# A change to a kernel

A Trainium2 kernel in raw Bass. Each change is traced through the code before it is run; then its result is given, and at the end why.

## The inputs

The reference program's inputs, by name, type and shape:

~~~text
L0_attn_a_x: float32 [8, 1024, 256]
L0_attn_a_Wqkv: float32 [256, 768]
L0_attn_a_bqkv: float32 [768]
L0_attn_a_Wout: float32 [256, 256]
L0_attn_a_bout: float32 [256]
L0_attn_a_Wgate: float32 [256, 256]
L0_attn_a_bgate: float32 [256]
L0_attn_a_pos_bias: float32 [40, 16]
L0_attn_b_W1: float32 [256, 768]
L0_attn_b_b1: float32 [768]
L0_attn_b_W2: float32 [256, 256]
L0_attn_b_b2: float32 [256]
L0_ffn_gate_w: float32 [32, 256]
L0_ffn_gate_b: float32 [32]
L0_ffn_w1: float32 [32, 257, 1024]
L0_ffn_w2: float32 [32, 1025, 256]
~~~

## The kernel

This version passes the check below. Parts that the changes do not touch are left out, as marked.

~~~python
from contextlib import ExitStack
import concourse.bass as bass
from concourse import mybir
P = 128
F32 = mybir.dt.float32
BF16 = mybir.dt.bfloat16
ALU = mybir.AluOpType
ACT = mybir.ActivationFunctionType
AX = mybir.AxisListType
B, N, D = 8, 1024, 256
NT = N // P
KD = D // P
H, HD = 16, 16
G, HG = 4, 4
PARTS = 3
PART_PAIRS = ((0, 0), (1, 1), (2, 0), (0, 1), (1, 0), (0, 2))
QK_ROWS = len(PART_PAIRS) * HD
ALL_ROWS = QK_ROWS + PARTS
NE, HE, TOPK = 32, 1024, 8
EPS = 1e-5
NEG = -1e30
LOWEST = -3e38
# ... lines 23 to 35 left out
    first, second = count(1), count(2)
# ... lines 37 to 46 left out
def layer_norm_stats(dve, act_sem, dve_sem, stats, mv, std, rstd):
    done = 0
    for t in range(B * NT):
        dve.bn_aggr(mv[:, t, :], stats[:, t, :]).then_inc(dve_sem, 1)
    done += B * NT
    dve.wait_ge(dve_sem, done)
    dve.tensor_scalar(std[:, :], mv[:, :, 1], EPS, None, ALU.add).then_inc(dve_sem, 1)
    done += 1
    dve.wait_ge(act_sem, 1)
    dve.reciprocal(rstd[:, :], std[:, :]).then_inc(dve_sem, 1)
    return done
STATS_STEPS = B * NT + 1
# ... lines 59 to 99 left out
        for n, step in enumerate(steps):
# ... lines 101 to 105 left out
    first = [("z", 0, 0), ("zt", 0, 0), ("z", 0, 1), ("zt", 0, 1)] + projection("q", 0, 0) + projection("k", 0, 0)
# ... lines 107 to 110 left out
    seq = []
# ... lines 112 to 137 left out
    for step in seq:
        out.append(step)
        if step[0] in "qk":
            out += waiting
            waiting = division(*step)
        elif waiting and (step[0] in ("S", "mx", "v", "zt", "ot") or step[0] == "PV" and step[4] in (3, 7)):
# ... lines 144 to 151 left out
def band_attention(nc, x, x_sb, stats, ident, w, scratch):
    BY_TOKEN, BY_RESIDUE = 4, 3
    seq = band_schedule()
# ... lines 155 to 159 left out
        for step in seq:
            if step[0] in kinds:
                total[name] = nth[name, step] = total.get(name, 0) + 1
    for step in seq:
# ... lines 164 to 170 left out
    def before(b, g, back=1):
        n = b * G + g - back
        return divmod(n, G) if n >= 0 else None
    with ExitStack() as ctx:
        sb = lambda name, shape, dt=F32: ctx.enter_context(nc.sbuf_tensor("a_" + name, shape, dt))
        sem = lambda name: ctx.enter_context(nc.semaphore("a_" + name))
        wqk = sb("wqk", [P, 2, KD, H, HD])
        wv = sb("wv", [P, KD, D])
        wout = sb("wout", [P, KD, D])
        wgate = sb("wgate", [P, KD, D])
        bqk = sb("bqk", [P, 2, 2])
        row_home = sb("row_home", [AT_ROWS + HG * PARTS, 2, N], BF16)
        bias_rows = row_home[0:PARTS, 0, 0:3 * D].rearrange("a (n d) -> a n d", n=3)
        ones_rows = row_home[0:PARTS, 1, 0:P]
        neg_rows = row_home[AT_ROWS:AT_ROWS + HG * PARTS, :, :]
        ident16 = sb("ident16", [P, P], BF16)
# ... lines 187 to 191 left out
        mv = sb("mv", [P, B * NT, 2])
        rstd = sb("rstd", [P, B * NT])
        std = sb("std", [P, B * NT])
        V_BIAS, GATE_BIAS, OUT_BIAS = range(3)
# ... lines 196 to 218 left out
        outT_ps = ctx.enter_context(nc.psum_tensor("a_outT_ps", [P, N], F32))
        x_loaded = [sem(f"x_loaded{n}") for n in range(B // 2)]
        norm_steps, std_ready, bias_in = sem("norm_steps"), sem("std_ready"), sem("bias_in")
# ... lines 222 to 226 left out
        with ExitStack() as setup:
            ssb = lambda name, shape, dt=F32: setup.enter_context(nc.sbuf_tensor("a_" + name, shape, dt))
            ssem = lambda name: setup.enter_context(nc.semaphore("a_" + name))
# ... lines 230 to 232 left out
            row = ssb("row", [1, 3, D])
            row_parts = ssb("row_parts", [1, PARTS, 3, D], BF16)
            picked = ssb("picked", [P, 8, 2])
            weights_in, rows_in, ident_made, line_steps, lines_moved, row_steps = (
                ssem(n) for n in ("weights_in", "rows_in", "ident_made", "line_steps", "lines_moved", "row_steps"))
            n_loads = 2 * KD + 4 + 3
            n_lines = 4 + 1 + len(NEAR) + 2 * len(FAR)
            with nc.Block() as block:
                @block.sync
                def _(sp):
                    def quarter(n):
                        sp.dma_start(x_sb[:, 2 * n * NT:2 * (n + 1) * NT, :],
                                     x[2 * n:2 * n + 2].rearrange("b (i p) d -> p (b i) d", p=P)).then_inc(x_loaded[n], 16)
                    quarter(0)
                    with nc.allow_non_contiguous_dma(reason="heads' weights and biases, loaded once"):
                        for m in range(2):
                            for kd in range(KD):
                                sp.dma_start(wqk[:, m, kd, :, :], w["qkv"][kd * P:(kd + 1) * P, m * D:(m + 1) * D].rearrange(
                                    "p (h d) -> p h d", d=HD)).then_inc(weights_in, 16)
                            for half in range(2):
                                lo = m * D + half * P
                                sp.dma_start(bqk[:, m, half:half + 1], w["bqkv"][lo:lo + P].rearrange("(p a) -> p a", a=1)
                                             ).then_inc(weights_in, 16)
                    sp.dma_start(wv[:, :, :], w["qkv"][:, 2 * D:3 * D].rearrange("(k p) n -> p k n", p=P)).then_inc(weights_in, 16)
                    sp.dma_start(wout[:, :, :], w["out"].rearrange("(k p) n -> p k n", p=P)).then_inc(weights_in, 16)
                    sp.dma_start(wgate[:, :, :], w["gate"].rearrange("(k p) n -> p k n", p=P)).then_inc(weights_in, 16)
                    for n, line in enumerate((w["bqkv"][2 * D:3 * D], w["bgate"], w["bout"])):
                        sp.dma_start(row[:, n, :], line.rearrange("(a n) -> a n", a=1)).then_inc(rows_in, 16)
                    for n in range(1, B // 2):
                        quarter(n)
                    sp.wait_ge(row_steps, 6)
                    sp.dma_start(bias_rows[:, :, :], row_parts[0:1, :, :, :]).then_inc(rows_in, 16)
                    sp.wait_ge(weights_in, 16 * n_loads)
                    sp.wait_ge(rows_in, 64)
                @block.gpsimd
                def _(pool):
                    pool.memset(ident[:, :], 0.0).then_inc(ident_made, 1)
                    pool.memset(ident16[:, :], 0.0).then_inc(ident_made, 1)
                    pool.wait_ge(ident_made, 2)
                    for eye in (ident, ident16):
                        pool.affine_select(out=eye[:, :], in_=eye[:, :], compare_op=ALU.not_equal, fill=1.0, base=0,
                                           pattern=[[-1, P]], channel_multiplier=1).then_inc(ident_made, 1)
                    pool.memset(ones_rows[:, :], 1.0)
                    pool.memset(v_near[:, :, :, :], 0.0)
                    pool.memset(v_far[:, :, :], 0.0)
                    pool.memset(v_stage[:, :, :, :], 1.0).then_inc(ident_made, 1)
                    pool.wait_ge(ident_made, 5)
                    for stack in k_near + k_far:
                        pool.memset(stack[QK_ROWS:ALL_ROWS, :, :], 1.0)
                @block.scalar
                def _(act):
                    with nc.allow_non_contiguous_dma(reason="640 biases, transposed"):
                        act.dma_start(pos[:, :], w["pos_bias"].rearrange("o h -> h o")).then_inc(lines_moved, 16)
                    act.wait_ge(line_steps, n_lines)
                    for kind, (rows, line) in enumerate(((BLK, LINE_N), (RES, LINE_F))):
                        for lines, name in ((line_k, "line_k"), (line_q, "line_q")):
                            act.dma_start(scratch[f"{name}{kind}"].ap(), lines[kind][:, :].unsqueeze(1).to_broadcast([H, rows, line])
                                          ).then_inc(lines_moved, 16)
                    act.wait_ge(lines_moved, 80)
                    for kind, (rows, line) in enumerate(((BLK, LINE_N), (RES, LINE_F))):
                        for tile, name in ((bias_k[:, :, kind, :], "line_k"), (bias_q[kind][:, :, :], "line_q")):
                            windows = bass.AP(scratch[f"{name}{kind}"].ap().tensor, rows - 1, [[line - 1, rows], [rows * line, H], [1, 64]])
                            for lo in range(0, P, rows):
                                act.dma_start(tile[lo:lo + rows, :, :], windows).then_inc(bias_in, 16)
                    act.wait_ge(norm_steps, 2 * NT + 1)
                    act.activation(std[:, 0:2 * NT], std[:, 0:2 * NT], ACT.Sqrt).then_inc(std_ready, 1)
# ... lines 299 to 349 left out
        filled, taken_dve, taken_act = (sem(n) for n in ("filled", "taken_dve", "taken_act"))
# ... lines 351 to 366 left out
        with nc.Block() as block:
# ... lines 368 to 447 left out
            def _(pe):
# ... lines 449 to 459 left out
                def products(dst, rows, h, left, right, ahead, start):
                    for blk in range(N // BLK):
                        i, c = divmod(blk, 4)
                        lo = BLK * blk - (0 if ahead else BLK)
                        first, last = max(lo, 0), min(lo + 64, N)
# ... lines 465 to 473 left out
                def quarter(dst, kind, b, part, n):
# ... lines 475 to 479 left out
                    weights, bias = {"v": (wv, V_BIAS), "gate": (wgate, GATE_BIAS), "op": (wout, OUT_BIAS)}[kind]
                    to = dst[:, n * D:(n + 1) * D]
                    for kd in range(KD):
                        tokens = flatT[:, (n * KD + kd) * P:(n * KD + kd + 1) * P] if kind == "op" else \
# ... lines 484 to 780 left out
DEPTH = 3
# ... lines 782 to 785 left out
def dense_schedule():
    def projections(b, half):
        out = []
        for which in "qk":
            out += [(which, b, half)] + [(step, b, half, which) for step in ("part0", "rest1", "part1", "part2", "spill")]
        return out
    def tokens(b):
        return [step for i4 in range(2) for step in (("z", b, i4), ("zt", b, i4))]
    def values(b):
        return [("v", b, i4) for i4 in range(2)]
    def beat_units(kind, b, g):
        return [(kind, b, g, u, h) for u in range(UNITS) for h in range(HG if u < 4 else HG // 2)]
    def maxima(b, g):
        out = [[] for _ in range(BEATS)]
        units = beat_units("mx", b, g)
        for n, step in enumerate(units):
            out[n * (BEATS - 5) // len(units)].append(step)
        out[BEATS - 5].append(("mred", b, g))
        out[BEATS - 3] += [("mt", b, g), ("mrow", b, g)]
        return out
# ... lines 806 to 816 left out
    def others(b, g):
        out = [[] for _ in range(BEATS)]
        def put(steps, first, every=1):
# ... lines 820 to 823 left out
        elif b:
            put(outputs(b - 1), 4)
            put([("stats", b - 1, i4) for i4 in range(2)], 14)
        if b < B - 1:
            if g == 0:
                put(tokens(b + 1), 10)
            if g in (1, 3):
                put(projections(b + 1, g // 2), 5)
# ... lines 832 to 840 stand in the diff
            ahead, after = divmod(b * G + g + 2, G), divmod(b * G + g + 1, G)
            beside = others(b, g)
            tops = maxima(*after) if after[0] < B else [[]] * BEATS
            if ahead[0] < B:
                seq.append(("stack",) + ahead)
            for n, step in enumerate(beat_units("S", b, g)):
# ... lines 847 to 850 left out
                for _ in range((h > 0) if u < 4 else 1 + h):
                    if left:
                        seq.append(left.pop(0))
                        if seq[-1][3] == UNITS - 1:
                            seq.append(("ote",) + seq[-1][1:3])
                seq += tops[n] + beside[n]
# ... lines 857 to 862 stand in the diff
    BY_ACT = ("S", "zt", "v", "at")
    nth, total = {}, {}
    for name, kinds in {"filled": BY_DVE + BY_ACT, "taken_dve": BY_DVE, "taken_act": BY_ACT, "qk": ("q", "k"), **{kind: (kind,) for kind in (
            "S", "PV", "ote", "z", "mred", "part0", "rest1", "part1", "part2", "mrow")}}.items():
        for step in seq:
            if step[0] in kinds:
                total[name] = nth[name, step] = total.get(name, 0) + 1
    for step in seq:
# ... lines 871 to 876 left out
    def before(b, g, back=1):
# ... lines 878 to 881 left out
    last_pieces = {}
# ... lines 883 to 960 stand in the diff
        parts = [sb(f"parts{m}", [P, PARTS, N], BF16) for m in range(2)]
        q_stack = [sb(f"q_stack{n}", [ALL_ROWS, HG, N], BF16) for n in range(DEPTH)]
        k_stack = [sb(f"k_stack{n}", [ALL_ROWS, HG, N], BF16) for n in range(DEPTH)]
        v1 = [sb(f"v1_{n}", [P, NT, H, HD + 1]) for n in range(2)]
        probs = [sb(f"probs{n}", [P, N]) for n in range(2 * HG)]
        tops = sb("tops", [P, HG, 4 * NT + NT // 2])
        neg_off = sb("neg_off", [P, HG, NT])
        neg_max = sb("neg_max", [P, HG, NT])
        neg_parts = sb("neg_parts", [P, PARTS, HG, NT], BF16)
        neg_rows = sb("neg_rows", [PARTS * HG * NT, P], BF16)
        outT = sb("outT", [P, N])
        recip = sb("recip", [P, NT, HG])
        flat = sb("flat", [P, NT, D])
# ... lines 974 to 980 stand in the diff
            sem(n) for n in ("part0_done", "rest1_done", "part1_done", "part2_done", "mrows_in"))
# ... lines 982 to 988 stand in the diff
        def probs_of(b, g, u, h):
            return probs[HG * (((b * G + g) * UNITS + u) % 2) + h]
        def stack_of(b, g):
            return (b * G + g) % DEPTH
        with nc.Block() as block:
            @block.sync
            def _(sp):
                for step in seq:
                    kind = step[0]
                    if kind == "spill":
# ... lines 999 to 1001 left out
                        if b:
                            for g in (2 * half, 2 * half + 1):
                                n = stack_of(b - 1, g)
                                sp.wait_ge(stacked[n], STACK * count(f"stack{n}", "stack", b - 1, g))
                        for part in range(PARTS):
                            sp.dma_start(scratch["parts"].ap()[m, half, :, part], parts[m][:, part, :]).then_inc(spilled[m], 16)
                    elif kind == "stack":
# ... lines 1009 to 1014 left out
                        for m, stack in enumerate((q_stack, k_stack)):
                            for row0, part, parts_n in runs(m):
                                src = scratch["parts"].ap()[m, g // 2, g % 2 * HG:(g % 2 + 1) * HG, part:part + parts_n]
                                sp.dma_start(stack[n][row0 * HD:(row0 + parts_n) * HD, :, :],
                                             src.rearrange("h a d n -> (a d) h n")).then_inc(stacked[n], 16)
                    elif kind == "mrow":
                        _, b, g = step
                        sp.wait_ge(taken_dve, count("taken_dve", "mt", b, g))
                        sp.dma_start(q_stack[stack_of(b, g)][QK_ROWS:ALL_ROWS, :, :], neg_rows[:, :]).then_inc(mrows_in, 16)
# ... lines 1024 to 1030 stand in the diff
                        pool.wait_ge(taken_act, count("taken_act", *step))
                        blocks = probs_of(b, g, u, h)[:, :].rearrange("p (j q) -> p j q", q=P)
                        pool.affine_select(out=blocks, in_=blocks, compare_op=ALU.is_ge, fill=0.0, base=0,
                                           pattern=[[0, NT], [1, P]], channel_multiplier=-1).then_inc(masked, 1)
                    elif step[0] == "rest1":
                        _, b, half, which = step
                        pool.wait_ge(part0_done, count("part0", "part0", b, half, which))
                        pool.tensor_tensor(full[:, :], full[:, :], parts["qk".index(which)][:, 0, :], ALU.subtract).then_inc(rest1_done, 1)
                    elif step[0] == "part2":
                        _, b, half, which = step
                        m = "qk".index(which)
                        pool.wait_ge(part1_done, count("part1", "part1", b, half, which))
# ... lines 1043 to 1049 stand in the diff
                        by = users[n]
                        if by[0] in BY_DVE:
                            pe.wait_ge(taken_dve, nth["taken_dve", by])
                        else:
                            pe.wait_ge(taken_act, nth["taken_act", by])
# ... lines 1055 to 1060 stand in the diff
                        if u == 0 and h == 0:
                            if kind == "S":
                                pe.wait_ge(mrows_in, 16 * count("mrow", "mrow", b, g))
                            else:
                                pe.wait_ge(stacked[n], STACK * count(f"stack{n}", "stack", b, g))
# ... lines 1066 to 1076 left out
                            for tile, at in (unit_tiles if kind == "S" else unit_maxima)(u):
                                at += base
                                lo, end = (P * tile + P, N) if kind == "S" else (0, P * tile)
# ... lines 1080 to 1085 left out
                    elif kind == "PV":
# ... lines 1087 to 1090 left out
                        else:
                            pe.wait_ge(taken_act, count("taken_act", "S", b, g, u, HG - 1 if u < 4 else HG // 2 - 1))
                        if begins:
                            if prev := before(b, g):
                                pe.wait_ge(ote_done, count("ote", "ote", *prev))
                            pe.wait_ge(taken_act, count("taken_act", "v", b, 1))
                        for j, at in [(4 * n + i, 512 * n + P * i) for i in range(4)] if u == 0 else [unit_tiles(u)[n]]:
                            first, last = (at, at + P) if u == 0 else (lo, hi)
                            at -= P * j if u == 0 else P * (j + 1)
                            for h in range(HG):
                                src, base = (probs_of(b, g, u, h), at) if u < 4 else (probs_of(b, g, u, h // 2), at + 512 * (h % 2))
# ... lines 1102 to 1134 left out
                    elif kind == "mt":
# ... lines 1136 to 1138 left out
                        pe.transpose(dst[:, :].bitcast(BF16)[0:PARTS * HG * NT, 0:P], neg_parts[:, :, :, :].rearrange("p a h i -> p (a h i)"),
                                     ident16[:, :]).then_inc(filled, 1)
# ... lines 1141 to 1147 left out
                    elif kind == "at":
                        _, b, i4 = step
                        pe.wait_ge(taken_dve, count("taken_dve", "ot", b, G - 1))
# ... lines 1151 to 1156 left out
                    elif kind == "op":
                        _, b, i4 = step
                        pe.wait_ge(taken_act, count("taken_act", "at", b, i4))
                        dst = slot_free(step)
                        for i in range(4):
                            for kd in range(KD):
                                pe.matmul(dst[:, i * D:(i + 1) * D], flatT[:, (i * KD + kd) * P:(i * KD + kd + 1) * P], wout[:, kd, :],
                                          start=kd == 0, stop=False)
                            ins = pe.matmul(dst[:, i * D:(i + 1) * D], ones_rows[:, :], bias_rows[:, OUT_BIAS, :], start=False, stop=True)
# ... lines 1166 to 1176 stand in the diff
                        _, b, i4 = step
                        if i4 or b:
                            dve.wait_ge(filled, count("filled", "zt", b - 1 + i4, 1 - i4))
                        for i in range(4):
# ... lines 1181 to 1188 stand in the diff
                        for u in range(1, UNITS):
                            for tile, at in unit_maxima(u):
                                first = NT * u + at // P
                                ins = dve.tensor_reduce(neg_off[:, :, tile], tops[:, :, first:first + tile], AX.X, ALU.max, negate=True)
# ... lines 1193 to 1195 left out
                        dve.scalar_tensor_tensor(out=neg_max[:, :, :], in0=tops[:, :, 0:NT], scalar=-1.0, in1=neg_off[:, :, :],
                                                 op0=ALU.mult, op1=ALU.min).then_inc(mred_chain, 1)
# ... lines 1198 to 1201 left out
                        dve.tensor_tensor(neg_max[:, :, :], neg_max[:, :, :], neg_parts[:, 0, :, :], ALU.subtract).then_inc(mred_chain, 1)
# ... lines 1203 to 1205 left out
                        dve.tensor_tensor(neg_parts[:, 2, :, :], neg_max[:, :, :], neg_parts[:, 1, :, :], ALU.subtract).then_inc(mred_done, 1)
                    elif kind == "stats":
                        _, b, i4 = step
                        dve.wait_ge(taken_dve, count("taken_dve", "op", b, i4))
                        for t in range(b * NT + 4 * i4, b * NT + 4 * i4 + 4):
                            dve.bn_stats(stats[:, t, :], x_sb[:, t, :])
                    elif kind in BY_DVE:
# ... lines 1213 to 1219 left out
                            src = src[:, :].rearrange("p (c k) -> p c k", k=P) if u < 4 else src[:, :].rearrange("p (h c k) -> p h c k", h=2, k=P)
                            ins = dve.tensor_reduce(out, src, AX.X, ALU.max)
# ... lines 1222 to 1227 stand in the diff
                            _, b, g = step
                            if prev := before(b, g):
                                dve.wait_ge(mrows_in, 16 * count("mrow", "mrow", *prev))
                            ins = dve.tensor_copy(neg_rows[:, :], src[:, :].bitcast(BF16)[0:PARTS * HG * NT, 0:P])
                        elif kind == "ot":
                            _, b, g = step
                            o = src[:, :].rearrange("p (i h d) -> p i h d", i=NT, h=HG)
                            dve.reciprocal(recip[:, :, :], o[:, :, :, HD]).then_inc(recip_done, 1)
                            dve.wait_ge(recip_done, b * G + g + 1)
                            ins = dve.tensor_tensor(flat[:, :, g * HG * HD:(g + 1) * HG * HD].rearrange("p i (h d) -> p i h d", d=HD),
                                                    o[:, :, :, 0:HD], recip[:, :, :].unsqueeze(3).to_broadcast([P, NT, HG, HD]), ALU.mult)
                        elif kind == "op":
                            _, b, i4 = step
                            xt = x_sb[:, b * NT + 4 * i4:b * NT + 4 * i4 + 4, :].rearrange("p i d -> p (i d)")
                            ins = dve.tensor_tensor(xt, src[:, :], xt, ALU.add)
# ... lines 1243 to 1249 stand in the diff
                        _, b, g, u, h = step
# ... lines 1251 to 1254 left out
                        act.activation(probs_of(b, g, u, h)[:, :], slot_of(step)[:, :], ACT.Exp).then_inc(taken_act, 1)
                    elif kind == "ote":
# ... lines 1257 to 1260 left out
                        act.activation(outT[:, :], outT_ps[:, :], ACT.Copy).then_inc(ote_done, 1)
                    elif kind == "part0":
                        _, b, half, which = step
                        m = "qk".index(which)
                        act.wait_ge(taken_dve, count("taken_dve", which, b, half))
# ... lines 1266 to 1273 left out
                    elif kind in ("zt", "v", "at"):
# ... lines 1275 to 1277 left out
                        if kind == "zt":
# ... lines 1279 to 1284 stand in the diff
                                act.wait_ge(filled, count("filled", "op", b - 1 + i4, 1 - i4))
                            ins = act.activation(flatT[:, :], src, ACT.Copy)
# ... lines 1287 to 1293 stand in the diff
        mv = sb("mv", [P, B * NT, 2])
        rstd = sb("rstd", [P, B * NT])
# ... lines 1296 to 1304 left out
        w1_in = [sem(f"w1_in{n}") for n in range(SLOTS)]
        w2_in = [sem(f"w2_in{n}") for n in range(SLOTS)]
# ... lines 1307 to 1315 left out
        with ExitStack() as setup:
            ssb = lambda name, shape: setup.enter_context(nc.sbuf_tensor(tag + name, shape, F32))
            std = ssb("std", [P, B * NT])
            b1 = ssb("b1", [NE, HE])
            gw = ssb("gw", [NE, D])
            small_in, stat_steps, std_ready, turned = (
                setup.enter_context(nc.semaphore(tag + n)) for n in ("small_in", "stat_steps", "std_ready", "turned"))
            with nc.Block() as block:
                @block.sync
                def _(sp):
                    sp.dma_start(b1[:, :], w["w1"][:, D, :]).then_inc(small_in, 16)
                    sp.dma_start(gw[:, :], w["gate_w"]).then_inc(small_in, 16)
                    for q in range(4):
                        sp.dma_start(b2[32 * q:32 * q + NE, :], w["w2"][:, HE, :]).then_inc(small_in, 16)
                        with nc.allow_non_contiguous_dma(reason="32 biases"):
                            sp.dma_start(gate_b[32 * q:32 * q + NE, :], w["gate_b"].rearrange("(e a) -> e a", a=1)).then_inc(small_in, 16)
                    for n in range(SLOTS):
                        load_w1(sp, n, n)
                        load_w2(sp, n, n)
                @block.scalar
                def _(act):
                    act.wait_ge(stat_steps, STATS_STEPS)
                    act.activation(std[:, :], std[:, :], ACT.Sqrt).then_inc(std_ready, 1)
                @block.tensor
                def _(pe):
                    pe.wait_ge(small_in, 160)
                    for c in range(HE // P):
                        pe.transpose(bank[0][:, c * NE:(c + 1) * NE], b1[:, c:HE:HE // P], ident[0:NE, 0:NE])
                    for kd in range(KD):
                        ins = pe.transpose(bank[1][:, kd * NE:(kd + 1) * NE], gw[:, kd * P:(kd + 1) * P], ident[0:NE, 0:NE])
                    ins.then_inc(turned, 1)
                @block.vector
                def _(dve):
                    layer_norm_stats(dve, std_ready, stat_steps, stats, mv, std, rstd)
                    dve.wait_ge(turned, 1)
                    dve.tensor_copy(b1T[:, :, :].rearrange("p c e -> p (c e)"), bank[0][:, 0:HE // P * NE])
                    dve.tensor_copy(gate_wT[:, :, :].rearrange("p k e -> p (k e)"), bank[1][:, 0:KD * NE])
        with ExitStack() as choose:
            ssb = lambda name, shape: choose.enter_context(nc.sbuf_tensor(tag + name, shape, F32))
            ssem = lambda name: choose.enter_context(nc.semaphore(tag + name))
# ... lines 1356 to 1361 left out
            z_ready_act = ssem("z_ready_act")
            z_ready, z_turned, zT_ready, logits_done, logits_ready = (
                ssem(n) for n in ("z_ready", "z_turned", "zT_ready", "logits_done", "logits_ready"))
            top_steps, exp_ready, w_ready, w_turned, wtok_ready = (
                ssem(n) for n in ("top_steps", "exp_ready", "w_ready", "w_turned", "wtok_ready"))
            merge_done, merged_ready, merged_turned = (ssem(n) for n in ("merge_done", "merged_ready", "merged_turned"))
            CH = B * NT // 4
# ... lines 1369 to 1375 stand in the diff
                        gq, i = divmod(c, NT)
# ... lines 1377 to 1461 left out
                def _(dve):
# ... lines 1463 to 1475 left out
                    def top_mark(gq):
                        if gq:
                            dve.wait_ge(top_steps, 5 * gq)
                        dve.match_replace(marked[:, :], top[:, gq, :], logits[:, gq, :], LOWEST).then_inc(top_steps, 1)
                    def top_weights(gq):
# ... lines 1481 to 1483 left out
                        dve.scalar_tensor_tensor(out=wT[:, gq, :], in0=marked[:, :], scalar=LOWEST, in1=wT[:, gq, :],
                                                 op0=ALU.is_equal, op1=ALU.mult).then_inc(top_steps, 1)
                        dve.wait_ge(top_steps, 5 * gq + 5)
                        dve.tensor_scalar(wT[:, gq, :], wT[:, gq, :], inv[:, gq, :], None, ALU.mult).then_inc(w_ready, 1)
# ... lines 1488 to 1503 left out
                    for n in range(0, B * NT, 2):
# ... lines 1505 to 1511 left out
                        if n == 12:
# ... lines 1513 to 1518 stand in the diff
                    dve.wait_ge(merged_turned, 1)
# ... lines 1520 to 1524 left out
        with ExitStack() as run:
            rsb = lambda name, shape: run.enter_context(nc.sbuf_tensor(tag + name, shape, F32))
            rsem = lambda name: run.enter_context(nc.semaphore(tag + name))
# ... lines 1528 to 1531 left out
            cleared, lhs1_ready, hid_done, hid_ready, hid_turned, pre_ready, hidT_ready, out_done, out_ready, moved = (
                rsem(n) for n in ("cleared", "lhs1_ready", "hid_done", "hid_ready", "hid_turned", "pre_ready",
# ... lines 1534 to 1586 left out
                def _(pool):
                    for n in range(2):
                        pool.memset(lhs1[n][:, :, :, :], 0.0).then_inc(cleared, 1)
                        pool.memset(hidT[n][:, :, :, :], 0.0).then_inc(cleared, 1)
                    pool.wait_ge(cleared, 4)
                    def emit(it, last=False):
                        for half in range(2):
                            wait(pool, hid_done, it, lambda i: 4 * (2 * i + half - 1) if 2 * i + half >= 2 else None)
                            pool.tensor_copy(lhs1[half][:, :, :, 0:B],
                                             mergedT[:, :, bass.ds(it * 8 + 4 * half, 4), :]).then_inc(lhs1_ready, 1)
                    pairs(pool, emit)
                    for u in range(UNITS_OUT):
                        for q in range(2, 4):
                            pool.wait_ge(taken, 2 * u + q - 1)
                            xt = two_tiles(u, q)
                            pool.tensor_tensor(xt, spare[:, q - 2, :], xt, ALU.add).then_inc(added, 1)
# ... lines 1603 to 1729 left out
def build(nc, a, out):
    scratch = {f"{name}{kind}": nc.dram_tensor(f"{name}{kind}_dram", [H, rows, line], dt)
               for kind, (rows, line) in enumerate(((BLK, LINE_N), (RES, LINE_F))) for name, dt in (("line_k", F32), ("line_q", BF16))}
    scratch["values"] = nc.dram_tensor("values_dram", [2, N, H * (HD + 1)], F32)
    scratch["parts_near"] = nc.dram_tensor("parts_near_dram", [2, 2, 2, 8, PARTS, HD, N], BF16)
    scratch["parts"] = nc.dram_tensor("parts_dram", [2, 2, 8, PARTS, HD, N], BF16)
    attn_a = {"qkv": a["L0_attn_a_Wqkv"], "bqkv": a["L0_attn_a_bqkv"], "out": a["L0_attn_a_Wout"], "bout": a["L0_attn_a_bout"],
              "gate": a["L0_attn_a_Wgate"], "bgate": a["L0_attn_a_bgate"], "pos_bias": a["L0_attn_a_pos_bias"]}
    attn_b = {"qkv": a["L0_attn_b_W1"], "bqkv": a["L0_attn_b_b1"], "out": a["L0_attn_b_W2"], "bout": a["L0_attn_b_b2"]}
    experts = {"gate_w": a["L0_ffn_gate_w"], "gate_b": a["L0_ffn_gate_b"], "w1": a["L0_ffn_w1"], "w2": a["L0_ffn_w2"]}
    scratch["outputs"] = nc.dram_tensor("outputs_dram", [B, NE, D], F32)
# ... lines 1741 to 1748 stand in the diff
        "L0_ffn_gate_w", "L0_ffn_gate_b", "L0_ffn_w1", "L0_ffn_w2"]
# ... lines 1750 to 1764 left out
~~~

## The check

Each version is built for the chip and then run in the instruction-level simulator with its race detector on. The run must end, and the outputs must be finite and agree with the reference within bounds. A version can fail by a data race, a semaphore race, a deadlock, NaN or inf, wrong values, a read of memory that it has not written, or a refusal by the build. The simulator fills memory that was never written with NaN and refuses most reads of bytes that still belong to an earlier tile.

## Change 1, to the kernel above

~~~diff
--- before.py
+++ after.py
@@ -832,9 +832,9 @@
             if g == 2:
                 put(values(b + 1), 6, 3)
         return out
-    seq = tokens(0) + projections(0, 0) + [("stack", 0, 0)] + projections(0, 1) + [("stack", 0, 1)] + values(0)
-    for steps in maxima(0, 0):
-        seq += steps
+    seq = tokens(0) + projections(0, 0) + [("stack", 0, 0)] + values(0)
+    first, second = [step for steps in maxima(0, 0) for step in steps], projections(0, 1)
+    seq += first[:6] + second[:6] + first[6:12] + second[6:] + [("stack", 0, 1)] + first[12:]
     left = []
     for b in range(B):
         for g in range(G):
@@ -857,6 +857,11 @@
             left += pieces(b, g, UNITS - 1)
     seq += left + [("ote", B - 1, G - 1)]
     return seq + outputs(B - 1) + [("stats", B - 1, i4) for i4 in range(2)]
+def dense_constants(nc, ctx):
+    sb = lambda name, shape, dt=F32: ctx.enter_context(nc.sbuf_tensor("b_" + name, shape, dt))
+    return {"wqk": sb("wqk", [P, 2, KD, H, HD]), "wv": sb("wv", [P, KD, H, HD]), "wout": sb("wout", [P, KD, D]), "bqk": sb("bqk", [P, 2, 2]),
+            "bias_rows": sb("bias_rows", [PARTS, 2, D], BF16), "ones_rows": sb("ones_rows", [PARTS, P], BF16),
+            "ident16": sb("ident16", [P, P], BF16), "later": sb("later", [P, P], BF16)}
 def dense_attention(nc, x_sb, stats, ident, w, scratch):
     seq = dense_schedule()
     BY_DVE = ("mx", "q", "k", "ot", "op", "mt")
@@ -883,78 +888,16 @@
     for step in seq:
         if step[0] == "PV":
             last_pieces[step[1:4]] = step
-    wq_cols = lambda m, kd: w["qkv"][kd * P:(kd + 1) * P, :].rearrange("p (h m d) -> p h m d", m=3, d=HD)[:, :, m, :]
-    bias_of = lambda m: w["bqkv"].rearrange("(h m d) -> h m d", m=3, d=HD)[:, m, :]
     with ExitStack() as ctx:
         sb = lambda name, shape, dt=F32: ctx.enter_context(nc.sbuf_tensor("b_" + name, shape, dt))
         sem = lambda name: ctx.enter_context(nc.semaphore("b_" + name))
-        wqk = sb("wqk", [P, 2, KD, H, HD])
-        wv = sb("wv", [P, KD, H, HD])
-        wout = sb("wout", [P, KD, D])
-        bqk = sb("bqk", [P, 2, 2])
-        bias_rows = sb("bias_rows", [PARTS, 2, D], BF16)
-        ones_rows = sb("ones_rows", [PARTS, P], BF16)
-        ident16 = sb("ident16", [P, P], BF16)
-        later = sb("later", [P, P], BF16)
         mv = sb("mv", [P, B * NT, 2])
         rstd = sb("rstd", [P, B * NT])
+        std = sb("std", [P, B * NT])
         V_BIAS, OUT_BIAS = range(2)
-        with ExitStack() as setup:
-            ssb = lambda name, shape, dt=F32: setup.enter_context(nc.sbuf_tensor("b_" + name, shape, dt))
-            ssem = lambda name: setup.enter_context(nc.semaphore("b_" + name))
-            std = ssb("std", [P, B * NT])
-            row = ssb("row", [1, 2, D])
-            row_parts = ssb("row_parts", [1, PARTS, 2, D], BF16)
-            weights_in, rows_in, stat_steps, std_ready, pool_steps, row_steps = (
-                ssem(n) for n in ("weights_in", "rows_in", "stat_steps", "std_ready", "pool_steps", "row_steps"))
-            n_loads = 3 * KD + 2 * 2 + 1
-            with nc.Block() as block:
-                @block.sync
-                def _(sp):
-                    with nc.allow_non_contiguous_dma(reason="heads' weights and biases, loaded once"):
-                        for m in range(2):
-                            for kd in range(KD):
-                                sp.dma_start(wqk[:, m, kd, :, :], wq_cols(m, kd)).then_inc(weights_in, 16)
-                            for half in range(2):
-                                sp.dma_start(bqk[:, m, half:half + 1], bias_of(m)[8 * half:8 * half + 8, :]).then_inc(weights_in, 16)
-                        for kd in range(KD):
-                            sp.dma_start(wv[:, kd, :, :], wq_cols(2, kd)).then_inc(weights_in, 16)
-                        sp.dma_start(wout[:, :, :], w["out"].rearrange("(k p) n -> p k n", p=P)).then_inc(weights_in, 16)
-                        sp.dma_start(row[:, V_BIAS, :].rearrange("a (h d) -> a h d", d=HD), bias_of(2).rearrange("(a h) d -> a h d", a=1)
-                                     ).then_inc(rows_in, 16)
-                    sp.dma_start(row[:, OUT_BIAS, :], w["bout"].rearrange("(a n) -> a n", a=1)).then_inc(rows_in, 16)
-                    sp.wait_ge(row_steps, 5)
-                    sp.dma_start(bias_rows[:, :, :], row_parts[0:1, :, :, :]).then_inc(rows_in, 16)
-                    sp.wait_ge(weights_in, 16 * n_loads)
-                    sp.wait_ge(rows_in, 48)
-                @block.gpsimd
-                def _(pool):
-                    pool.memset(ones_rows[:, :], 1.0)
-                    pool.memset(ident16[:, :], 0.0).then_inc(pool_steps, 1)
-                    pool.memset(later[:, :], 0.0).then_inc(pool_steps, 1)
-                    pool.wait_ge(pool_steps, 2)
-                    pool.affine_select(out=ident16[:, :], in_=ident16[:, :], compare_op=ALU.not_equal, fill=1.0, base=0,
-                                       pattern=[[-1, P]], channel_multiplier=1).then_inc(pool_steps, 1)
-                    pool.affine_select(out=later[:, :], in_=later[:, :], compare_op=ALU.is_ge, fill=NEG, base=0,
-                                       pattern=[[-1, P]], channel_multiplier=1).then_inc(pool_steps, 1)
-                    pool.wait_ge(pool_steps, 4)
-                @block.scalar
-                def _(act):
-                    act.wait_ge(stat_steps, STATS_STEPS)
-                    act.activation(std[:, :], std[:, :], ACT.Sqrt).then_inc(std_ready, 1)
-                @block.vector
-                def _(dve):
-                    layer_norm_stats(dve, std_ready, stat_steps, stats, mv, std, rstd)
-                    dve.wait_ge(rows_in, 32)
-                    for part in range(PARTS):
-                        dve.tensor_copy(row_parts[:, part, :, :], row[:, :, :]).then_inc(row_steps, 1)
-                        if part < PARTS - 1:
-                            dve.wait_ge(row_steps, 2 * part + 1)
-                            dve.tensor_tensor(row[:, :, :], row[:, :, :], row_parts[:, part, :, :], ALU.subtract).then_inc(row_steps, 1)
-                            dve.wait_ge(row_steps, 2 * part + 2)
-                    dve.wait_ge(weights_in, 16 * n_loads)
-                    dve.tensor_scalar(bqk[:, 0, :], bqk[:, 0, :], HD ** -0.5, None, ALU.mult).then_inc(stat_steps, 1)
-                    dve.tensor_scalar(wqk[:, 0, :, :, :], wqk[:, 0, :, :, :], HD ** -0.5, None, ALU.mult).then_inc(stat_steps, 1)
+        wqk, wv, wout, bqk, bias_rows, ones_rows, ident16, later = (
+            w[name] for name in ("wqk", "wv", "wout", "bqk", "bias_rows", "ones_rows", "ident16", "later"))
+        stat_steps, std_ready = sem("stat_steps"), sem("std_ready")
         zb = sb("zb", [P, 4, D])
         zT = sb("zT", [P, KD, N])
         full = sb("full", [P, N])
@@ -974,7 +917,7 @@
         flatT = sb("flatT", [P, N])
         slots = [ctx.enter_context(nc.psum_tensor(f"b_slot{n}", [P, N], F32)) for n in range(SLOTS_PS)]
         outT_ps = ctx.enter_context(nc.psum_tensor("b_outT_ps", [P, N], F32))
-        cleared, filled, taken_dve, taken_act = (sem(n) for n in ("cleared", "filled", "taken_dve", "taken_act"))
+        cleared, v_cleared, filled, taken_dve, taken_act = (sem(n) for n in ("cleared", "v_cleared", "filled", "taken_dve", "taken_act"))
         masked, pv_done, ote_done, z_ready, mred_chain, mred_done, recip_done = (
             sem(n) for n in ("masked", "pv_done", "ote_done", "z_ready", "mred_chain", "mred_done", "recip_done"))
         part0_done, rest1_done, part1_done, part2_done, mrows_in = (
@@ -982,7 +925,7 @@
         spilled = [sem(f"spilled{n}") for n in range(2)]
         stacked = [sem(f"stacked{n}") for n in range(DEPTH)]
         SPILL, STACK = 16 * PARTS, 16 * sum(len(runs(which)) for which in range(2))
-        N_CLEARED = DEPTH + 2 + 2
+        N_CLEARED = DEPTH + 2
         MRED = 5
         def slot_of(step):
             return slots[(nth["filled", step] - 1) % SLOTS_PS]
@@ -1024,7 +967,7 @@
             @block.gpsimd
             def _(pool):
                 for n in range(2):
-                    pool.memset(v1[n][:, :, :, :], 1.0).then_inc(cleared, 1)
+                    pool.memset(v1[n][:, :, :, :], 1.0).then_inc(v_cleared, 1)
                 for step in seq:
                     if step[0] == "S" and step[3] == 0:
                         _, b, g, u, h = step
@@ -1043,7 +986,6 @@
                         pool.tensor_tensor(parts[m][:, 2, :], full[:, :], parts[m][:, 1, :], ALU.subtract).then_inc(part2_done, 1)
             @block.tensor
             def _(pe):
-                pe.wait_ge(cleared, N_CLEARED)
                 def slot_free(step):
                     n = nth["filled", step] - 1 - SLOTS_PS
                     if n >= 0:
@@ -1055,6 +997,8 @@
                     return slot_of(step)
                 for step in seq:
                     kind = step[0]
+                    if step[:3] == ("mx", 0, 0) and step[3:] == (0, 0):
+                        pe.wait_ge(cleared, N_CLEARED)
                     if kind in ("S", "mx"):
                         _, b, g, u, h = step
                         n = stack_of(b, g)
@@ -1166,11 +1110,8 @@
                         ins.then_inc(filled, 1)
             @block.vector
             def _(dve):
-                for n in range(DEPTH):
-                    dve.memset(k_stack[n][QK_ROWS:ALL_ROWS, :, :], 1.0).then_inc(cleared, 1)
-                dve.memset(outT_ps[:, :], 0.0).then_inc(cleared, 1)
-                dve.memset(neg_off[:, :, :], -LOWEST).then_inc(cleared, 1)
-                dve.wait_ge(cleared, N_CLEARED)
+                layer_norm_stats(dve, std_ready, stat_steps, stats, mv, std, rstd)
+                dve.wait_ge(stat_steps, STATS_STEPS + 1)
                 for step in seq:
                     kind = step[0]
                     if kind == "z":
@@ -1181,8 +1122,14 @@
                             t = b * NT + 4 * i4 + i
                             ins = dve.tensor_scalar(zb[:, i, :], x_sb[:, t, :], mv[:, t, 0:1], rstd[:, t:t + 1], ALU.subtract, ALU.mult)
                         ins.then_inc(z_ready, 1)
+                        if (b, i4) == (0, 1):
+                            dve.memset(k_stack[0][QK_ROWS:ALL_ROWS, :, :], 1.0).then_inc(cleared, 1)
+                            dve.memset(outT_ps[:, :], 0.0).then_inc(cleared, 1)
+                            dve.memset(neg_off[:, :, :], -LOWEST).then_inc(cleared, 1)
                     elif kind == "mred":
                         _, b, g = step
+                        if (b, g) == (0, 0):
+                            dve.wait_ge(cleared, N_CLEARED)
                         dve.wait_ge(taken_dve, count("taken_dve", "mx", b, g, UNITS - 1, HG // 2 - 1))
                         if prev := before(b, g):
                             dve.wait_ge(filled, count("filled", "mt", *prev))
@@ -1222,6 +1169,9 @@
                         elif kind in ("q", "k"):
                             _, b, half = step
                             m = "qk".index(kind)
+                            if (kind, b, half) == ("k", 0, 0):
+                                for stack in k_stack[1:]:
+                                    dve.memset(stack[QK_ROWS:ALL_ROWS, :, :], 1.0).then_inc(cleared, 1)
                             hold(dve, part2_done, count("qk", *step) - 1)
                             ins = dve.tensor_scalar(full[:, :], src[:, :], bqk[:, m, half:half + 1], None, ALU.add)
                         elif kind == "mt":
@@ -1243,7 +1193,8 @@
                         ins.then_inc(taken_dve, 1)
             @block.scalar
             def _(act):
-                act.wait_ge(cleared, N_CLEARED)
+                act.wait_ge(stat_steps, STATS_STEPS)
+                act.activation(std[:, :], std[:, :], ACT.Sqrt).then_inc(std_ready, 1)
                 for step in seq:
                     kind = step[0]
                     if kind == "S":
@@ -1279,6 +1230,8 @@
                             ins = act.activation(zT[:, :, i4 * 4 * P:(i4 + 1) * 4 * P].rearrange("p k (i q) -> p i k q", q=P),
                                                  src.rearrange("p (i k q) -> p i k q", i=4, k=KD), ACT.Copy)
                         elif kind == "v":
+                            if not b:
+                                act.wait_ge(v_cleared, 2)
                             ins = act.activation(v1[b % 2][:, 4 * i4:4 * i4 + 4, :, 0:HD], src.rearrange("p (i h d) -> p i h d", i=4, d=HD), ACT.Copy)
                         else:
                             if i4 or b:
@@ -1287,7 +1240,7 @@
                         ins.then_inc(taken_act, 1)
 SLOTS = 4
 QUADS = NE // 4
-def ffn(nc, x_sb, stats, ident, w, scratch, tag, out=None):
+def ffn(nc, x_sb, stats, ident, w, scratch, tag, out=None, beside=None):
     with ExitStack() as ctx:
         sb = lambda name, shape, dt=F32: ctx.enter_context(nc.sbuf_tensor(tag + name, shape, dt))
         sem = lambda name: ctx.enter_context(nc.semaphore(tag + name))
@@ -1369,7 +1322,53 @@
             def tile_at(n):
                 c, q = divmod(n, 4)
                 return (4 * (c // NT) + q) * NT + c % NT
+            if beside:
+                row = choose.enter_context(nc.sbuf_tensor(tag + "row", [1, 2, D], F32))
+                row_parts = choose.enter_context(nc.sbuf_tensor(tag + "row_parts", [1, PARTS, 2, D], BF16))
+                weights_in, rows_in, row_steps = (ssem(n) for n in ("weights_in", "rows_in", "row_steps"))
+                dense, wd = beside
+                n_loads = 3 * KD + 2 * 2 + 1
+                wq_cols = lambda m, kd: wd["qkv"][kd * P:(kd + 1) * P, :].rearrange("p (h m d) -> p h m d", m=3, d=HD)[:, :, m, :]
+                bias_of = lambda m: wd["bqkv"].rearrange("(h m d) -> h m d", m=3, d=HD)[:, m, :]
             with nc.Block() as block:
+                @block.sync
+                def _(sp):
+                    if beside:
+                        with nc.allow_non_contiguous_dma(reason="heads' weights and biases, loaded once"):
+                            sp.dma_start(row[:, 0, :].rearrange("a (h d) -> a h d", d=HD), bias_of(2).rearrange("(a h) d -> a h d", a=1)
+                                         ).then_inc(rows_in, 16)
+                            sp.dma_start(row[:, 1, :], wd["bout"].rearrange("(a n) -> a n", a=1)).then_inc(rows_in, 16)
+                            for m in range(2):
+                                for kd in range(KD):
+                                    sp.dma_start(dense["wqk"][:, m, kd, :, :], wq_cols(m, kd)).then_inc(weights_in, 16)
+                                for half in range(2):
+                                    sp.dma_start(dense["bqk"][:, m, half:half + 1], bias_of(m)[8 * half:8 * half + 8, :]).then_inc(weights_in, 16)
+                            for kd in range(KD):
+                                sp.dma_start(dense["wv"][:, kd, :, :], wq_cols(2, kd)).then_inc(weights_in, 16)
+                            sp.dma_start(dense["wout"][:, :, :], wd["out"].rearrange("(k p) n -> p k n", p=P)).then_inc(weights_in, 16)
+                        sp.wait_ge(row_steps, 9)
+                        sp.dma_start(dense["bias_rows"][:, :, :], row_parts[0:1, :, :, :]).then_inc(rows_in, 16)
+                        sp.wait_ge(rows_in, 48)
+                @block.gpsimd
+                def _(pool):
+                    if beside:
+                        eye, later = dense["ident16"], dense["later"]
+                        pool.memset(eye[:, :], 0.0).then_inc(row_steps, 1)
+                        pool.memset(later[:, :], 0.0).then_inc(row_steps, 1)
+                        pool.wait_ge(row_steps, 2)
+                        pool.affine_select(out=eye[:, :], in_=eye[:, :], compare_op=ALU.not_equal, fill=1.0, base=0,
+                                           pattern=[[-1, P]], channel_multiplier=1).then_inc(row_steps, 1)
+                        pool.affine_select(out=later[:, :], in_=later[:, :], compare_op=ALU.is_ge, fill=NEG, base=0,
+                                           pattern=[[-1, P]], channel_multiplier=1).then_inc(row_steps, 1)
+                        pool.wait_ge(row_steps, 4)
+                        pool.memset(dense["ones_rows"][:, :], 1.0)
+                        pool.wait_ge(rows_in, 32)
+                        for part in range(PARTS):
+                            pool.tensor_copy(row_parts[:, part, :, :], row[:, :, :]).then_inc(row_steps, 1)
+                            if part < PARTS - 1:
+                                pool.wait_ge(row_steps, 2 * part + 5)
+                                pool.tensor_tensor(row[:, :, :], row[:, :, :], row_parts[:, part, :, :], ALU.subtract).then_inc(row_steps, 1)
+                                pool.wait_ge(row_steps, 2 * part + 6)
                 @block.tensor
                 def _(pe):
                     def logit(c):
@@ -1513,6 +1512,10 @@
                             top_mark(1)
                         if n == 18:
                             top_weights(1)
+                    if beside:
+                        dve.wait_ge(weights_in, 16 * n_loads)
+                        dve.tensor_scalar(dense["bqk"][:, 0, :], dense["bqk"][:, 0, :], HD ** -0.5, None, ALU.mult)
+                        dve.tensor_scalar(dense["wqk"][:, 0, :, :, :], dense["wqk"][:, 0, :, :, :], HD ** -0.5, None, ALU.mult)
                     dve.wait_ge(merge_done, B * NT)
                     for gq in range(2):
                         dve.tensor_copy(merged[:, gq, :], bank[gq][:, 0:D]).then_inc(merged_ready, 1)
@@ -1741,8 +1744,10 @@
     with (nc.sbuf_tensor("x_sb", [P, B * NT, D], F32) as x_sb, nc.sbuf_tensor("ident", [P, P], F32) as ident,
           nc.sbuf_tensor("stats", [P, B * NT, 6], F32) as stats):
         band_attention(nc, a["L0_attn_a_x"], x_sb, stats, ident, attn_a, scratch)
-        ffn(nc, x_sb, stats, ident, experts, scratch, "f1_")
-        dense_attention(nc, x_sb, stats, ident, attn_b, scratch)
+        with ExitStack() as dense:
+            constants = dense_constants(nc, dense)
+            ffn(nc, x_sb, stats, ident, experts, scratch, "f1_", beside=(constants, attn_b))
+            dense_attention(nc, x_sb, stats, ident, constants, scratch)
         ffn(nc, x_sb, stats, ident, experts, scratch, "f2_", out)
 _INS = ["L0_attn_a_x", "L0_attn_a_Wqkv", "L0_attn_a_bqkv", "L0_attn_a_Wout", "L0_attn_a_bout", "L0_attn_a_Wgate",
         "L0_attn_a_bgate", "L0_attn_a_pos_bias", "L0_attn_b_W1", "L0_attn_b_b1", "L0_attn_b_W2", "L0_attn_b_b2",
~~~

### Trace

1. Hunks, in order.
- dense_schedule prologue: `values(0)` moves ahead of `projections(0, 1)`; `maxima(0, 0)` is interleaved with `projections(0, 1)`.
- dense_constants: eight SBUF tensors under names "b_...".
- dense_attention: the setup block goes, `std` becomes permanent, and `stat_steps`/`std_ready` move to the outer stack.
- Semaphores: `v_cleared` is new; N_CLEARED goes from DEPTH+4 to DEPTH+2.
- Pool: v1 memsets increment `v_cleared`.
- PE: the wait on `cleared` moves to the first "mx".
- DVE: norm statistics come first; memsets move into z(0,1) and k(0,0); a wait is added at mred(0,0).
- ACT: the Sqrt is added, the `cleared` wait goes, and "v" waits on `v_cleared`.
- ffn: `beside` adds SP and Pool functions, `row`, `row_parts`, three semaphores and two DVE scalings.
- build: the constants enclose f1 and the dense layer.

2. Prologue order. `projections(0, 1)` has 12 steps, q with its five then k with its five, so `second[:6]` is exactly the q half. PSUM pieces cover 4.5 x N per head, which matches 18 mx steps plus mred, mt and mrow. `first[:6]` and `first[6:12]` are then all mx, and `first[12:]` holds the last six with mred, mt and mrow in order. The first of all is ("mx",0,0,0,0).

3. Can the new order deadlock? Engines follow seq. PE's mx(0,0) waits `stacked[n], STACK * count(...)` for stack(0,0), which precedes it. stack(0,1) reads `g // 2` = half 0, spilled earlier still. stack(0,2), which needs half 1, is appended in the loop, after spill of k01. DVE's q(0,1) holds `part2_done` at 2, met by k00's part2, also earlier. Slot indices and `users` come from the same seq, so a slot's earlier user is always earlier. Every printed dependence points backwards; there is no cycle.

4. Does `values(0)` moving forward expose zT? Its readers are q, k and v of batch 0, all ahead of zt(1,0), which is put in group 0's beats. ACT overwrites zT only after the transposes of zt(1,·) fill their slot, and the Trainium skill's page on TensorE states that matmuls start and complete in program order. The earlier reads are therefore finished.

5. Counts of `stat_steps`: 64 bn_aggr bring 64, tensor_scalar 65 = STATS_STEPS, reciprocal 66. ACT waits 65, takes the square root and raises `std_ready` to 1; DVE waits 1, takes the reciprocal, then `dve.wait_ge(stat_steps, STATS_STEPS + 1)` is 66. The first z reads mv and rstd after that. Old increments 67 and 68 have gone with the scalings, and nothing waits for them.

6. Counts of `cleared`: N_CLEARED = 3 + 2 = 5. At z(0,1) DVE makes three (k_stack[0], outT_ps, neg_off); at k(0,0) it makes two (k_stack[1], k_stack[2]). The sum is 5, all from DVE, and both precede mx(0,0,0,0) in seq. The PE test `step[:3] == ("mx", 0, 0) and step[3:] == (0, 0)` matches a five-tuple once.

7. Who meets those bytes before the wait? k_stack rows 96 to 98 are touched by the memset alone until a score matmul; the SP DMA fills rows 0 to 95 only. outT_ps is a separate PSUM tensor, so PE writes to slots use other banks; the first PV comes after the first mx on the same engine. neg_off is next written in mred(0,0), where `dve.wait_ge(cleared, N_CLEARED)` stands ahead of the tensor_reduce. The DVE stretch between needs no read of them.

8. ACT lost its initial wait; what did that protect? It writes v1, and the Pool memset of 1.0 must land first. At b = 0 `act.wait_ge(v_cleared, 2)` covers both buffers, so b = 1 is covered by program order too. PE's PV waits `taken_act` for v(b,1), inheriting the order for column HD. Its other early steps, zt and the parts, read slots and `full` behind `filled`, `taken_dve` and `rest1_done`. Closed.

9. ffn loads. `weights_in`: 2 x (2 + 2) = 8, wv 2, wout 1, total 11; n_loads = 6 + 4 + 1 = 11. DVE waits 176 before scaling bqk and wqk, so all loads have landed, wv and wout too. `rows_in`: two DMAs give 32, on which Pool waits; the third is issued only after `row_steps` reaches 9, so it cannot contribute to 32. SP ends at 48.

10. `row_steps`: memsets 2, wait 2; affine_selects 4, wait 4; copy 5, wait 5; subtract 6, wait 6; copy 7, wait 7; subtract 8, wait 8; copy 9. SP's 9 needs every one. Consecutive Pool accesses to row and row_parts are separated by these waits. All operands are SBUF, legal for Pool. Row indices 0 and 1 match V_BIAS and OUT_BIAS.

11. What orders these constants for the dense block? ones_rows' memset and the two DVE scalings carry no increment. The block ends before the dense block begins, and f1's run block lies between; engines have left the choose block by then. DMA completion is covered by DVE's 176 and SP's 48. With `beside` None in f2, both new functions are empty and no wait is left behind, as the SP waits are inside the `if`.

12. Space in dense_attention, bytes per partition: constants 10000, mv/rstd/std 1024, zb/zT/full 16384, parts and stacks 61440, v1 17408, probs 32768, tops to neg_rows 1280, outT/recip/flat/flatT 16512, then x_sb, ident, stats 67584. The total is 224400, against 229376 active. The figure of 208 KiB after descriptor scratch is below the old total (224144) already, so it cannot be the limit in force here. The growth is only the 256 bytes of std. In f1 the growth is 10000, plus 5120 for row and row_parts during choose; its remaining tensors are left out, so that total cannot be formed.

13. Duplicates: whether the choose block already has SP or Pool functions, or tensors named like the new ones, lies in left-out lines. No printed line shows a clash.

14. Weighing. No printed fault remains. The riskiest new access is PE's first read of the k_stack one-rows and its first write of outT_ps after late memsets, closed by `pe.wait_ge(cleared, N_CLEARED)` with exactly five increments. The residual doubt is f1's SBUF total, which would show as a build refusal. The forecast is a pass.

Verdict before the run: it passes the check (chance of passing: 80 in 100).

### Result

The version passed the check. It also gave the right result on a Trainium2 chip.

## Why change 1 passed

A near version failed with a data race:

~~~text
RaceCondition: Single-core race (core 0)
READ(b_rstd) without proper synchronization with prior op WRITE(b_rstd) which is DVE instruction #1283, but this READ is only synchronized with DVE instructions through #1282.
Prior Instruction I-43171 : DVE Reciprocal wait:S[b_std_ready]>=1 out=[dt.float32@b_rstd_set:[[64, 128], [1, 64]]] in=[dt.float32@b_std_set:[[64, 128], [1, 64]]]  update:S[b_stat_steps]++1
[cut]
~~~

From that version to this one:

~~~diff
--- before.py
+++ after.py
@@ -1112,4 +1112,5 @@
             def _(dve):
                 layer_norm_stats(dve, std_ready, stat_steps, stats, mv, std, rstd)
+                dve.wait_ge(stat_steps, STATS_STEPS + 1)
                 for step in seq:
                     kind = step[0]
@@ -1169,8 +1170,8 @@
                             _, b, half = step
                             m = "qk".index(kind)
-                            hold(dve, part2_done, count("qk", *step) - 1)
-                            if (kind, b, half) == ("q", 0, 1):
+                            if (kind, b, half) == ("k", 0, 0):
                                 for stack in k_stack[1:]:
                                     dve.memset(stack[QK_ROWS:ALL_ROWS, :, :], 1.0).then_inc(cleared, 1)
+                            hold(dve, part2_done, count("qk", *step) - 1)
                             ins = dve.tensor_scalar(full[:, :], src[:, :], bqk[:, m, half:half + 1], None, ALU.add)
                         elif kind == "mt":
~~~

The place where the near version broke is the first "z" step on DVE. With the setup block gone, `layer_norm_stats` runs on the same queue directly before the loop that reads its output as a scalar operand: `rstd[:, t:t + 1]`. The function's last instruction, `dve.reciprocal(rstd[:, :], std[:, :]).then_inc(dve_sem, 1)`, raises `stat_steps` but waits for nothing afterwards.

Counts: 64 `bn_aggr`, the `tensor_scalar` at 65 = STATS_STEPS, the reciprocal at 66. The added `dve.wait_ge(stat_steps, STATS_STEPS + 1)` waits for exactly that 66.

The near version lacks this line. Its message names the pair: a READ of `b_rstd` against the DVE Reciprocal, instruction #1283, while the reader is synchronized only through #1282. Queue order alone is not taken as completion. The second hunk does not touch `rstd`. It moves the memsets of `k_stack[1:]`, two of the five `cleared` increments, from q(0,1) to k(0,0). In `seq` q(0,1) stands after the first six "mx" steps, and PE waits for all five at the first of them, so by the printed order the old place would have left PE and DVE waiting on each other; the message does not report this. The Trainium skill's VectorE page gives the same rule: the pipeline drain does not make a same-engine read-after-write safe, and a per-partition statistic read as the next scalar operand was measured stale without a semaphore. Its case is a `tensor_reduce` result; this reciprocal without the wait on a chip is not run. In the kernel before the change the setup block's end and later DVE waits stood between reciprocal and "z".

The trace in hindsight. The forecast was right. Step 5 decided it: it counts 64, 65 and 66 and closes the read of `rstd` with `dve.wait_ge(stat_steps, STATS_STEPS + 1)`, the very line that the near version lacks. The last step ranked the `k_stack` rows and `outT_ps` as the riskiest access and did not name the read of `rstd`, which is the one that the message reports. Its choice has ground too: the second hunk moves two of the `cleared` increments ahead of the first "mx", the order that step 6 checks.

Step 12's open doubt over f1's space is settled for the build by the pass, and step 13's doubt over left-out names likewise. Step 2 took 18 "mx" steps with UNITS unprinted; the width `4 * NT + NT // 2` of `tops` supports it. Step 3 used `hold` and `users`, whose bodies are left out.

To carry over. When a setup block is removed and its last producer moves onto the queue of its first consumer, check that a wait that covers the producer, or an explicit drain, stands between them, even on one VectorE queue.
